# A change to a kernel

A Trainium2 kernel in Tile for eight cores. Each change is traced through the code before it is run; then its result is given, and at the end why.

## The inputs

From the reference program:

~~~python
kernel_name = 'mk_decoder_postln_d1_seqx_r4_ecc4c3'
~~~

The reference program's inputs, by name, type and shape, before any split over the cores:

~~~text
x: bfloat16 [32, 256, 256]
ctx_1024: bfloat16 [32, 120, 256]
fside_1xSxS2_0: bfloat16 [1, 256, 120]
L0_attn_Wq: bfloat16 [256, 256]
L0_attn_Wk: bfloat16 [16, 256]
L0_attn_Wv: bfloat16 [16, 256]
L0_xattn_W1: bfloat16 [256, 256]
L0_xattn_b1: bfloat16 [256]
L0_xattn_W2: bfloat16 [256, 256]
L0_xattn_b2: bfloat16 [256]
L0_ffn_Wg: bfloat16 [8, 256]
L0_ffn_W1: bfloat16 [8, 1024, 256]
L0_ffn_b1: bfloat16 [8, 1024]
L0_ffn_Wo: bfloat16 [256, 512]
L0_ffn_bo: bfloat16 [256]
~~~

## The kernel

This version passes the check below.

~~~python
import heapq
import concourse.bass as bass
import concourse.tile as tile
from concourse import mybir
BF = mybir.dt.bfloat16
F32 = mybir.dt.float32
ALU = mybir.AluOpType
ACTF = mybir.ActivationFunctionType
AX = mybir.AxisListType
ALL = [list(range(8))]
GROUPS = [[0, 1], [2, 3]]
TGS = [2 * len(bs) for bs in GROUPS]
NVS = [2 * t + 7 for t in TGS]
GOF = {b: (g, 2 * i) for g, bs in enumerate(GROUPS) for i, b in enumerate(bs)}
MESH = ("core_a", "core_b", "hbm")
def input_shard_spec():
    return {
        "x": (MESH, None, None),
        "ctx_1024": (MESH, None, None),
        "L0_ffn_W1": (MESH, None, None),
        "L0_ffn_b1": (MESH, None),
    }
def kernel(tc, ins, outs):
    nc = tc.nc
    x, ctxd, fside = ins["x"], ins["ctx_1024"], ins["fside_1xSxS2_0"]
    out = outs[0]
    from contextlib import ExitStack
    with ExitStack() as es:
        cp = es.enter_context(tc.sbuf_pool(name="cp", bufs=1))
        wp = es.enter_context(tc.sbuf_pool(name="wp", bufs=2))
        sp = es.enter_context(tc.sbuf_pool(name="sp", bufs=4))
        ps = es.enter_context(tc.psum_pool(name="ps", bufs=4))
        po = es.enter_context(tc.psum_pool(name="po", bufs=1))
        pm = es.enter_context(tc.psum_pool(name="pm", bufs=1))
        MT = ["m0"]
        x_n = [cp.tile([128, 2, 256], BF, name=f"x_n{b}") for b in range(4)]
        for b in range(4):
            nc.sync.dma_start(out=x_n[b][:], in_=x[b].rearrange("(p t) d -> p t d", t=2))
        wq_n = cp.tile([128, 2, 256], BF, name="wq_n")
        nc.scalar.dma_start(out=wq_n[:], in_=ins["L0_attn_Wq"].rearrange("(t p) d -> p t d", p=128))
        wkv_n = cp.tile([32, 256], BF, name="wkv_n")
        nc.scalar.dma_start(out=wkv_n[0:16, :], in_=ins["L0_attn_Wk"][:, :])
        nc.scalar.dma_start(out=wkv_n[16:32, :], in_=ins["L0_attn_Wv"][:, :])
        w1x = cp.tile([128, 2, 256], BF, name="w1x")
        nc.sync.dma_start(out=w1x[:], in_=ins["L0_xattn_W1"].rearrange("(t p) d -> p t d", p=128))
        w2x = cp.tile([128, 2, 256], BF, name="w2x")
        nc.sync.dma_start(out=w2x[:], in_=ins["L0_xattn_W2"].rearrange("(t p) d -> p t d", p=128))
        ctx_n = cp.tile([120, 4, 256], BF, name="ctx_n")
        nc.sync.dma_start(out=ctx_n[:], in_=ctxd.rearrange("b j d -> j b d"))
        fs = cp.tile([128, 2, 120], BF, name="fs")
        nc.sync.dma_start(out=fs[:], in_=fside[0].rearrange("(p t) j -> p t j", t=2))
        w1f = cp.tile([128, 8, 256], BF, name="w1f")
        nc.sync.dma_start(out=w1f[:], in_=ins["L0_ffn_W1"][0].rearrange("(k p) d -> p k d", p=128))
        wo_n = cp.tile([128, 2, 512], BF, name="wo_n")
        nc.sync.dma_start(out=wo_n[:], in_=ins["L0_ffn_Wo"].rearrange("(t p) d -> p t d", p=128))
        wg_n = cp.tile([8, 256], BF, name="wg_n")
        nc.sync.dma_start(out=wg_n[:], in_=ins["L0_ffn_Wg"][:, :])
        b1x = cp.tile([128, 2], BF, name="b1x")
        b2x = cp.tile([128, 2], BF, name="b2x")
        with nc.allow_non_contiguous_dma(reason="bias columns"):
            nc.sync.dma_start(out=b1x[:], in_=ins["L0_xattn_b1"].rearrange("(t p) -> p t", p=128))
            nc.sync.dma_start(out=b2x[:], in_=ins["L0_xattn_b2"].rearrange("(t p) -> p t", p=128))
        bo_b = cp.tile([128, 256], BF, name="bo_b")
        nc.sync.dma_start(out=bo_b[:], in_=ins["L0_ffn_bo"][:].partition_broadcast(128))
        ident = cp.tile([128, 128], BF, name="ident")
        nc.gpsimd.memset(ident[:], 0.0)
        nc.gpsimd.affine_select(out=ident[:], in_=ident[:], pattern=[[-1, 128]], compare_op=ALU.not_equal,
                                fill=1.0, base=0, channel_multiplier=1)
        negh = cp.tile([128, 8], F32, name="negh")
        nc.gpsimd.memset(negh[:], -0.5)
        mask = cp.tile([128, 8], F32, name="mask")
        nc.gpsimd.memset(mask[:], 1.0)
        nc.gpsimd.affine_select(out=mask[:], in_=mask[:], pattern=[[-16, 8]], compare_op=ALU.is_ge,
                                fill=0.0, base=0, channel_multiplier=1)
        nc.gpsimd.affine_select(out=mask[:], in_=mask[:], pattern=[[16, 8]], compare_op=ALU.is_ge,
                                fill=0.0, base=15, channel_multiplier=-1)
        upper = cp.tile([128, 128], BF, name="upper")
        nc.gpsimd.memset(upper[:], 1.0)
        nc.gpsimd.affine_select(out=upper[:], in_=upper[:], pattern=[[1, 128]], compare_op=ALU.is_gt,
                                fill=0.0, base=0, channel_multiplier=-1)
        ones = cp.tile([128, 128], BF, name="ones")
        nc.gpsimd.memset(ones[:], 1.0)
        one8 = cp.tile([128, 8], F32, name="one8")
        nc.gpsimd.memset(one8[:], 1.0)
        iota8 = cp.tile([128, 8], F32, name="iota8")
        nc.gpsimd.iota(iota8[:], pattern=[[1, 8]], base=0, channel_multiplier=0,
                       allow_small_or_imprecise_dtypes=True)
        iota512 = cp.tile([128, 8], F32, name="iota512")
        nc.gpsimd.iota(iota512[:], pattern=[[512, 8]], base=0, channel_multiplier=0,
                       allow_small_or_imprecise_dtypes=True)
        iotat = cp.tile([1, max(NVS)], F32, name="iotat")
        nc.gpsimd.iota(iotat[:], pattern=[[128, max(NVS)]], base=0, channel_multiplier=0,
                       allow_small_or_imprecise_dtypes=True)
        Xs = [nc.dram_tensor(f"Xs{g}", [8 * 512 + 128, 258], BF).ap() for g in range(2)]
        Ys = nc.dram_tensor("Ys", [NVS[0] * 128, 512], BF).ap()
        Cs = [nc.dram_tensor(f"Cs{g}", [TGS[g] * 256, 512], BF).ap() for g in range(2)]
        xg = [cp.tile([128, NVS[g], 258], BF, name=f"xg{g}") for g in range(2)]
        I32 = mybir.dt.int32
        nc.vector.memset(xg[0][:], 0.0)
        nc.gpsimd.memset(xg[0][:].bitcast(I32)[:, :, 128:129], 1 << 20)
        xs = [[cp.tile([128, 2, 258], BF, name=f"xs{b}_{k}") for k in range(2)] for b in range(4)]
        for b in range(4):
            for k in range(2):
                nc.gpsimd.memset(xs[b][k][:, :, 255:256], 1.0)
                nc.gpsimd.iota(xs[b][k][:].bitcast(I32)[:, :, 128:129], pattern=[[256, 2]],
                               base=256 * GOF[b][1] + k, channel_multiplier=2)
        def T(dst, src):
            nc.tensor.transpose(dst, src, ident[0:src.shape[0], 0:src.shape[0]])
        xT = [cp.tile([128, 2, 256], BF, name=f"xT{b}") for b in range(4)]
        def xpose(b):
            p = pm.tile([128, 2, 256], BF, name="p_t", tag=MT[0])
            for kt in range(2):
                for t in range(2):
                    T(p[:, kt, t * 128:(t + 1) * 128], x_n[b][:, t, kt * 128:(kt + 1) * 128])
            nc.vector.tensor_copy(xT[b][:], p[:])
        xpose(0)
        MT[0] = "m1"
        wqT = cp.tile([128, 2, 256], BF, name="wqT")
        p = pm.tile([128, 2, 256], BF, name="p_t", tag=MT[0])
        for kt in range(2):
            for mt in range(2):
                T(p[:, kt, mt * 128:(mt + 1) * 128], wq_n[:, mt, kt * 128:(kt + 1) * 128])
        nc.vector.tensor_copy(wqT[:], p[:])
        MT[0] = "m0"
        wvT = cp.tile([128, 2, 16], BF, name="wvT")
        wkr = cp.tile([128, 2, 8, 16], BF, name="wkr")
        p = pm.tile([128, 2, 32], BF, name="p_t", tag=MT[0])
        for kt in range(2):
            T(p[:, kt, :], wkv_n[:, kt * 128:(kt + 1) * 128])
        for kt in range(2):
            nc.vector.tensor_copy(wkr[:, kt], p[:, kt, 0:16].unsqueeze(1).to_broadcast([128, 8, 16]))
        nc.vector.tensor_copy(wvT[:], p[:, :, 16:32])
        qT = [cp.tile([128, 2, 256], BF, name=f"qT{b}") for b in range(4)]
        kT = [wp.tile([128, 8, 256], BF, name="kT", bufs=4) for b in range(4)]
        va = [cp.tile([128, 2, 17], BF, name=f"va{b}") for b in range(4)]
        def qkv(b):
            if b > 0:
                xpose(b)
            yield
            p = pm.tile([128, 2, 256], F32, name="p_t", tag=MT[0])
            for mt in range(2):
                for kt in range(2):
                    nc.tensor.matmul(p[:, mt, :], wqT[:, kt, mt * 128:(mt + 1) * 128], xT[b][:, kt, :],
                                     start=kt == 0, stop=kt == 1)
            nc.scalar.copy(qT[b][:], p[:])
            yield
            p = pm.tile([128, 256], F32, name="p_t", tag=MT[0])
            for kt in range(2):
                nc.tensor.matmul(p[:], wkr[:, kt].rearrange("p a b -> p (a b)"), xT[b][:, kt, :],
                                 start=kt == 0, stop=kt == 1)
            kr = wp.tile([128, 256], BF, name="kr")
            nc.vector.tensor_copy(kr[:], p[:])
            if b == 0:
                for j in range(8):
                    nc.vector.tensor_scalar(kT[b][:, j, :], kr[:], mask[:, j:j + 1], None, ALU.mult)
            else:
                nc.gpsimd.tensor_tensor(kT[b][:], kr[:].unsqueeze(1).to_broadcast([128, 8, 256]),
                                        mask[:].unsqueeze(2).to_broadcast([128, 8, 256]), ALU.mult)
            nc.gpsimd.memset(va[b][:, :, 16:17], 1.0)
            yield
            p = pm.tile([128, 2, 16], F32, name="p_t", tag=MT[0])
            for t in range(2):
                for kt in range(2):
                    nc.tensor.matmul(p[:, t, :], xT[b][:, kt, t * 128:(t + 1) * 128], wvT[:, kt, :],
                                     start=kt == 0, stop=kt == 1)
            nc.vector.tensor_copy(va[b][:, :, 0:16], p[:])
        def ln(z, outp, last=None):
            st = sp.tile([128, 2, 6], F32, name="st")
            mv = sp.tile([128, 2, 2], F32, name="mv")
            for t in range(2):
                nc.vector.bn_stats(st[:, t, :], z[:, t, :])
                nc.vector.bn_aggr(mv[:, t, :], st[:, t, :])
            rs = sp.tile([128, 2], F32, name="rs")
            ve = sp.tile([128, 2], F32, name="ve")
            nc.vector.tensor_scalar(ve[:], mv[:, :, 1], 1e-5, None, ALU.add)
            nc.gpsimd.tensor_tensor(rs[:], ve[:], negh[:, 0:2], ALU.pow)
            n = 256 if last is None else 255
            for t in range(2):
                nc.vector.tensor_scalar(outp[:, t, 0:n], z[:, t, 0:n], mv[:, t, 0:1], rs[:, t:t + 1],
                                        ALU.subtract, ALU.mult)
            if last is not None:
                for t in range(2):
                    nc.gpsimd.tensor_scalar(last[:, t:t + 1], z[:, t, 255:256], mv[:, t, 0:1], rs[:, t:t + 1],
                                            ALU.subtract, ALU.mult)
        x1 = [cp.tile([128, 2, 256], BF, name=f"x1_{b}") for b in range(4)]
        def attention(b):
            o = [po.tile([128, 16, 17], F32, name=f"o{t}", tag=f"o{t}") for t in range(2)]
            def pv(j, Ps):
                for mt in range(2):
                    for t in range(2):
                        for kt in range(2):
                            nc.tensor.matmul(o[t][:, mt * 8 + j, :], Ps[kt][:, mt, t * 128:(t + 1) * 128],
                                             va[b][:, kt, :], start=kt == 0, stop=kt == 1)
            prev = None
            for j in range(8):
                Ps = []
                for kt in range(2):
                    s = ps.tile([128, 2, 256], F32, name="s", tag="s")
                    nc.tensor.matmul(s[:], kT[b][:, j, kt * 128:(kt + 1) * 128], qT[b][:], start=True, stop=True)
                    P = wp.tile([128, 2, 256], BF, name="P", bufs=6)
                    nc.scalar.activation(P[:], s[:], ACTF.Exp, scale=0.25)
                    Ps.append(P)
                    if kt == 1 and prev is not None:
                        pv(j - 1, prev)
                    yield
                prev = Ps
            pv(7, prev)
            yield
            z = wp.tile([128, 2, 256], F32, name="z1", tag="z", bufs=4)
            for t in range(2):
                r = sp.tile([128, 16], F32, name="r16")
                nc.vector.reciprocal(r[:], o[t][:, :, 16])
                nc.vector.tensor_tensor(z[:, t, :].rearrange("p (h d) -> p h d", d=16), o[t][:, :, 0:16],
                                        r[:].unsqueeze(2).to_broadcast([128, 16, 16]), ALU.mult)
                nc.gpsimd.tensor_tensor(z[:, t, :], z[:, t, :], x_n[b][:, t, :], ALU.add)
            yield
            ln(z, x1[b])
        G = cp.tile([128, 2, 480], BF, name="G")
        mb = cp.tile([128, 4, 2, 120], F32, name="mb")
        def xprep():
            w2T = cp.tile([128, 2, 256], BF, name="w2T")
            p = pm.tile([128, 2, 256], BF, name="p_t", tag=MT[0])
            for kt in range(2):
                for mt in range(2):
                    T(p[:, kt, mt * 128:(mt + 1) * 128], w2x[:, mt, kt * 128:(kt + 1) * 128])
            nc.vector.tensor_copy(w2T[:], p[:])
            yield
            wcT = cp.tile([128, 2, 256], BF, name="wcT")
            p = pm.tile([128, 2, 256], F32, name="p_t", tag=MT[0])
            for it in range(2):
                for m in range(2):
                    nc.tensor.matmul(p[:, it, :], w1x[:, m, it * 128:(it + 1) * 128], w2T[:, m, :],
                                     start=m == 0, stop=m == 1)
            nc.vector.tensor_copy(wcT[:], p[:])
            yield
            wc = cp.tile([128, 2, 256], BF, name="wc")
            p = pm.tile([128, 2, 256], F32, name="p_t", tag=MT[0])
            for ot in range(2):
                for m in range(2):
                    nc.tensor.matmul(p[:, ot, :], w2T[:, m, ot * 128:(ot + 1) * 128], w1x[:, m, :],
                                     start=m == 0, stop=m == 1)
            nc.vector.tensor_copy(wc[:], p[:])
            yield
            bc = cp.tile([128, 2], F32, name="bc")
            p = pm.tile([128, 2], F32, name="p_t", tag=MT[0])
            for ot in range(2):
                for m in range(2):
                    nc.tensor.matmul(p[:, ot:ot + 1], w2T[:, m, ot * 128:(ot + 1) * 128], b1x[:, m:m + 1],
                                     start=m == 0, stop=m == 1)
            nc.vector.tensor_tensor(bc[:], p[:], b2x[:], ALU.add)
            bcr = cp.tile([128, 2, 128], BF, name="bcr")
            nc.vector.tensor_copy(bcr[:], bc[:].unsqueeze(2).to_broadcast([128, 2, 128]))
            yield
            ctxT = cp.tile([128, 2, 480], BF, name="ctxT")
            for kt in range(2):
                p = pm.tile([128, 480], BF, name="p_t", tag=MT[0])
                for b in range(4):
                    T(p[:, b * 120:(b + 1) * 120], ctx_n[:, b, kt * 128:(kt + 1) * 128])
                nc.vector.tensor_copy(ctxT[:, kt, :], p[:])
            yield
            kpT = cp.tile([128, 2, 480], BF, name="kpT")
            for ot in range(2):
                p = pm.tile([128, 480], F32, name="p_t", tag=MT[0])
                for kt in range(2):
                    nc.tensor.matmul(p[:], wcT[:, kt, ot * 128:(ot + 1) * 128], ctxT[:, kt, :],
                                     start=kt == 0, stop=kt == 1)
                nc.vector.tensor_scalar(kpT[:, ot, :], p[:], bc[:, ot:ot + 1], None, ALU.add)
            yield
            for it in range(2):
                p = pm.tile([128, 480], F32, name="p_t", tag=MT[0])
                for ot in range(2):
                    nc.tensor.matmul(p[:], wc[:, ot, it * 128:(it + 1) * 128], kpT[:, ot, :],
                                     start=ot == 0, stop=ot == 1)
                nc.vector.tensor_scalar(G[:, it, :], p[:], 1.0 / 16, None, ALU.mult)
            yield
            p = pm.tile([128, 4, 120], F32, name="p_t", tag=MT[0])
            for ot in range(2):
                nc.tensor.matmul(p[:].rearrange("p b j -> p (b j)"), bcr[:, ot, :], kpT[:, ot, :],
                                 start=ot == 0, stop=ot == 1)
            for t in range(2):
                nc.vector.scalar_tensor_tensor(mb[:, :, t, :], p[:], 1.0 / 16,
                                               fs[:, t, :].unsqueeze(1).to_broadcast([128, 4, 120]),
                                               ALU.mult, ALU.add)
        wall = cp.tile([128, 8, 2048], BF, name="wall")
        wgT = cp.tile([128, 2, 8], BF, name="wgT")
        woT = cp.tile([128, 4, 256], BF, name="woT")
        def fprep():
            w1c = cp.tile([128, 8, 256], BF, name="w1c")
            nc.gpsimd.tensor_tensor(w1c[:], w1f[:], w1f[:, :, 255:256].to_broadcast([128, 8, 256]), ALU.subtract)
            mine = cp.tile([128, 2, 1024], BF, name="mine")
            for kt in range(2):
                p = pm.tile([128, 8, 128], BF, name="p_t", tag=MT[0])
                for k in range(8):
                    T(p[:, k, :], w1c[:, k, kt * 128:(kt + 1) * 128])
                nc.vector.tensor_copy(mine[:, kt, :], p[:].rearrange("p a b -> p (a b)"))
                yield
            nc.sync.dma_start(out=mine[127:128, 1, :], in_=ins["L0_ffn_b1"][:, :])
            with tc.collective(replica_groups=ALL, shared_outs=[wall[:]], sems=1) as cc:
                (recv,) = cc.sems
                inc = cc.remote_dma_broadcast_einops(wall[:], mine[:].rearrange("p a b -> p (a b)"),
                                                     remote_sem=recv, repeat="R p f -> S p R f")
                cc.wait_inc(recv, inc, acquire=[wall[:]])
        def gprep():
            wgc = cp.tile([8, 256], BF, name="wgc")
            nc.gpsimd.tensor_tensor(wgc[:], wg_n[:], wg_n[:, 255:256].to_broadcast([8, 256]), ALU.subtract)
            p = pm.tile([128, 2, 8], BF, name="p_t", tag=MT[0])
            for kt in range(2):
                T(p[:, kt, :], wgc[:, kt * 128:(kt + 1) * 128])
            nc.vector.tensor_copy(wgT[:], p[:])
            yield
            p = pm.tile([128, 4, 256], BF, name="p_t", tag=MT[0])
            for k in range(4):
                for t in range(2):
                    T(p[:, k, t * 128:(t + 1) * 128], wo_n[:, t, k * 128:(k + 1) * 128])
            nc.vector.tensor_copy(woT[:], p[:])
        def transpose_tokens(dst, src):
            p = pm.tile([128, 2, 256], BF, name="p_t", tag=MT[0])
            for kt in range(2):
                for t in range(2):
                    T(p[:, kt, t * 128:(t + 1) * 128], src[:, t, kt * 128:(kt + 1) * 128])
            nc.vector.tensor_copy(dst[:], p[:])
        l255 = [cp.tile([128, 2], F32, name=f"l255_{b}") for b in range(4)]
        def xattn(b):
            x1T = wp.tile([128, 2, 256], BF, name="x1T")
            transpose_tokens(x1T, x1[b])
            p = pm.tile([128, 2, 120], F32, name="p_t", tag=MT[0])
            for t in range(2):
                for kt in range(2):
                    nc.tensor.matmul(p[:, t, :], x1T[:, kt, t * 128:(t + 1) * 128],
                                     G[:, kt, b * 120:(b + 1) * 120], start=kt == 0, stop=kt == 1)
            yield
            s2 = wp.tile([128, 2, 120], F32, name="s2")
            nm = sp.tile([128, 2], F32, name="nm")
            P2 = wp.tile([128, 2, 120], BF, name="P2")
            sm = sp.tile([128, 2], F32, name="sm")
            for t in range(2):
                nc.vector.tensor_tensor_reduce(s2[:, t, :], p[:, t, :], mb[:, b, t, :], -1.0, 3e38,
                                               ALU.add, ALU.min, nm[:, t:t + 1])
                nc.scalar.activation(P2[:, t, :], s2[:, t, :], ACTF.Exp, scale=-1.0, bias=nm[:, t:t + 1],
                                     accum_out=sm[:, t:t + 1])
            yield
            rm = sp.tile([128, 2], F32, name="rm")
            nc.vector.reciprocal(rm[:], sm[:])
            pt = pm.tile([120, 2, 128], BF, name="p_t", tag=MT[0])
            for t in range(2):
                T(pt[:, t, :], P2[:, t, :])
            P2T = wp.tile([120, 2, 128], BF, name="P2T")
            nc.vector.tensor_copy(P2T[:], pt[:])
            yield
            p = pm.tile([128, 2, 256], F32, name="p_t", tag=MT[0])
            for t in range(2):
                nc.tensor.matmul(p[:, t, :], P2T[:, t, :], ctx_n[:, b, :], start=True, stop=True)
            yield
            z = wp.tile([128, 2, 256], F32, name="z2", tag="z", bufs=4)
            for t in range(2):
                nc.vector.scalar_tensor_tensor(z[:, t, :], p[:, t, :], rm[:, t:t + 1], x1[b][:, t, :],
                                               ALU.mult, ALU.add)
            xsT = wp.tile([128, 2, 256], BF, name="xsT")
            ln(z, xs[b][0], last=l255[b])
            nc.vector.tensor_copy(xs[b][1][:, :, 0:255], xs[b][0][:, :, 0:255])
            yield
            transpose_tokens(xsT, xs[b][0])
            yield
            gate(b, xsT)
            rank(b)
            yield
            dispatch(b)
        x2b = [cp.tile([128, 2, 256], F32, name=f"x2b{b}") for b in range(4)]
        m8 = [cp.tile([128, TGS[g], 8], F32, name=f"m8_{g}") for g in range(2)]
        mi = [cp.tile([128, TGS[g], 8], mybir.dt.uint32, name=f"mi{g}") for g in range(2)]
        wts = [cp.tile([128, TGS[g], 2], F32, name=f"wts{g}") for g in range(2)]
        posi = [cp.tile([128, 2, TGS[g]], mybir.dt.uint32, name=f"posi{g}") for g in range(2)]
        erow = [cp.tile([1, NVS[g]], I32, name=f"erow{g}") for g in range(2)]
        ohall = [cp.tile([128, TGS[g], 8], BF, name=f"ohall{g}") for g in range(2)]
        emap = [cp.tile([1, NVS[g]], mybir.dt.int32, name=f"emap{g}") for g in range(2)]
        def gate(b, xsT):
            g, t0 = GOF[b]
            p = pm.tile([128, 2, 8], F32, name="p_t", tag=MT[0])
            for t in range(2):
                for kt in range(2):
                    nc.tensor.matmul(p[:, t, :], xsT[:, kt, t * 128:(t + 1) * 128], wgT[:, kt, :],
                                     start=kt == 0, stop=kt == 1)
            for t in range(2):
                nc.vector.max(m8[g][:, t0 + t, :], p[:, t, :])
                nc.vector.max_index(mi[g][:, t0 + t, :], m8[g][:, t0 + t, :], p[:, t, :])
        def rank(b):
            g, t0 = GOF[b]
            oh = wp.tile([128, 2, 2, 8], BF, name="oh")
            nc.vector.tensor_tensor(oh[:], iota8[:].unsqueeze(1).unsqueeze(1).to_broadcast([128, 2, 2, 8]),
                                    mi[g][:, t0:t0 + 2, 0:2].rearrange("p t k -> p k t").unsqueeze(3)
                                    .to_broadcast([128, 2, 2, 8]), ALU.is_equal)
            nc.vector.tensor_tensor(ohall[g][:, t0:t0 + 2, :], oh[:, 0], oh[:, 1], ALU.add)
            p = pm.tile([128, 2, 8], F32, name="p_t", tag=MT[0])
            nc.tensor.matmul(p[:].rearrange("p a b -> p (a b)"), upper[:],
                             ohall[g][:, t0:t0 + 2, :].rearrange("p a b -> p (a b)"),
                             start=True, stop=False, skip_group_check=True)
            for t in range(t0 + 1):
                lo = max(0, t + 1 - t0)
                nc.tensor.matmul(p[:, lo:, :], ones[:], ohall[g][:, t:t + 1, :].to_broadcast([128, 2 - lo, 8]),
                                 start=False, stop=t == t0, skip_group_check=True)
            slot = sp.tile([128, 2, 8], F32, name="slot")
            nc.vector.tensor_tensor(slot[:], p[:], iota512[:].unsqueeze(1).to_broadcast([128, 2, 8]), ALU.add)
            pr = sp.tile([128, 2, 2, 8], F32, name="pr")
            nc.vector.tensor_tensor(pr[:], oh[:], slot[:].unsqueeze(1).to_broadcast([128, 2, 2, 8]), ALU.mult)
            with nc.allow_low_precision(reason="small exact integers"):
                nc.vector.tensor_reduce(posi[g][:, :, t0:t0 + 2], pr[:], axis=AX.X, op=ALU.add)
            if g == 0:
                nc.gpsimd.tensor_copy(oh0[:, :, t0:t0 + 2, :], oh[:])
        scat = [[], []]
        oh0 = cp.tile([128, 2, TGS[0], 8], BF, name="oh0")
        posy = cp.tile([128, 2, TGS[0]], mybir.dt.uint32, name="posy")
        def gatherpos():
            TG = TGS[0]
            p = pm.tile([128, 8], F32, name="p_t", tag=MT[0])
            for t in range(TG):
                nc.tensor.matmul(p[:], ones[:], ohall[0][:, t, :], start=t == 0, stop=t == TG - 1)
            c0 = sp.tile([128, 8], F32, name="g0")
            nc.vector.tensor_scalar(c0[:], p[:], 63.5, 1073741824.0, ALU.add, ALU.add)
            cnt = sp.tile([128, 8], F32, name="g1")
            nc.vector.tensor_scalar(cnt[:], c0[:], -1073741824.0, None, ALU.add)
            inc = sp.tile([128, 8], F32, name="g2")
            nc.vector.tensor_tensor_scan(inc[:], one8[:], cnt[:], 0.0, ALU.mult, ALU.add)
            nc.vector.tensor_tensor(inc[:], inc[:], cnt[:], ALU.subtract)
            nc.vector.tensor_tensor(inc[:], inc[:], iota512[:], ALU.subtract)
            pr = sp.tile([128, 2, TG, 8], F32, name="g3", bufs=1)
            nc.vector.tensor_tensor(pr[:].rearrange("p k t e -> p (k t) e"), oh0[:].rearrange("p k t e -> p (k t) e"),
                                    inc[:].unsqueeze(1).to_broadcast([128, 2 * TG, 8]), ALU.mult)
            pf = sp.tile([128, 2, TG], F32, name="g4")
            nc.vector.tensor_reduce(pf[:], pr[:], axis=AX.X, op=ALU.add)
            nc.vector.tensor_tensor(posy[:], pf[:], posi[0][:], ALU.add)
        def dispatch(b):
            g, t0 = GOF[b]
            for t in range(2):
                for k in range(2):
                    d = nc.gpsimd.indirect_dma_start(
                        out=Xs[g][:, :],
                        out_offset=bass.IndirectOffsetOnAxis(ap=posi[g][:, k, t0 + t:t0 + t + 1], axis=0),
                        in_=xs[b][k][:, t, :], in_offset=None,
                        bounds_check=8 * 512 - 1, oob_is_err=False)
                    for o in scat[g]:
                        tc.declare_no_dep(d.ins, o, reason="slots of two pairs differ")
                    scat[g].append(d.ins)
        def tilemap(g):
            TG, NV = TGS[g], NVS[g]
            p = pm.tile([128, 8], F32, name="p_t", tag=MT[0])
            for t in range(TG):
                nc.tensor.matmul(p[:], ones[:], ohall[g][:, t, :], start=t == 0, stop=t == TG - 1)
            c0 = sp.tile([1, 8], F32, name="c0")
            nc.vector.tensor_scalar(c0[:], p[0:1, :], 63.5, 1073741824.0, ALU.add, ALU.add)
            cnt = sp.tile([1, 8], F32, name="cnt")
            nc.vector.tensor_scalar(cnt[:], c0[:], -1073741824.0, None, ALU.add)
            inc = sp.tile([1, 8], F32, name="inc")
            nc.vector.tensor_tensor_scan(inc[:], one8[0:1, :], cnt[:], 0.0, ALU.mult, ALU.add)
            ge = sp.tile([1, NV, 8], F32, name="ge", bufs=2)
            nc.vector.tensor_tensor(ge[:], iotat[:, 0:NV].unsqueeze(2).to_broadcast([1, NV, 8]),
                                    inc[:].unsqueeze(1).to_broadcast([1, NV, 8]), ALU.is_ge)
            ef = sp.tile([1, NV], F32, name="ef")
            nc.vector.tensor_reduce(ef[:], ge[:], axis=AX.X, op=ALU.add)
            nc.vector.tensor_scalar(emap[g][:], ef[:], 7.0, 2048.0, ALU.min, ALU.mult)
            gb = sp.tile([1, NV, 8], F32, name="gb", bufs=2)
            nc.vector.tensor_tensor(gb[:], ge[:], cnt[:].unsqueeze(1).to_broadcast([1, NV, 8]), ALU.mult)
            bf = sp.tile([1, NV], F32, name="bf")
            nc.vector.tensor_reduce(bf[:], gb[:], axis=AX.X, op=ALU.add)
            r0 = sp.tile([1, NV], F32, name="r0")
            nc.vector.scalar_tensor_tensor(r0[:], ef[:], 512.0, iotat[:, 0:NV], ALU.mult, ALU.add)
            r1 = sp.tile([1, NV], F32, name="r1")
            nc.vector.tensor_tensor(r1[:], r0[:], bf[:], ALU.subtract)
            nc.vector.tensor_scalar(erow[g][:], r1[:], 4096.0, None, ALU.min)
        def load(g, v):
            row = nc.values_load(erow[g][0:1, v:v + 1], engines=[mybir.EngineType.SP],
                                 min_val=0, max_val=4096,
                                 skip_runtime_bounds_check_because="the row is clamped to the spare tile")
            ld = nc.sync.dma_start(out=xg[g][:, v, :], in_=Xs[g][bass.ds(row, 128), :])
            for o in scat[g]:
                tc.add_manual_dep(ld.ins, o.name,
                                  mybir.DependencyInfo(mybir.DependencyClass.Sync, mybir.DependencyReason.DATA),
                                  reason="all scatters land first")
        def weights(g):
            TG = TGS[g]
            d = sp.tile([128, TG, 8], F32, name="d8")
            nc.vector.tensor_tensor(d[:], m8[g][:], m8[g][:, :, 0:1].to_broadcast([128, TG, 8]), ALU.subtract)
            eg = sp.tile([128, TG, 8], F32, name="eg")
            nc.scalar.activation(eg[:], d[:], ACTF.Exp)
            zs = sp.tile([128, TG], F32, name="zs")
            nc.vector.tensor_reduce(zs[:], eg[:], axis=AX.X, op=ALU.add)
            us = sp.tile([128, TG], F32, name="us")
            nc.vector.tensor_tensor(us[:], eg[:, :, 0], eg[:, :, 1], ALU.add)
            dn = sp.tile([128, TG], F32, name="dn")
            nc.vector.scalar_tensor_tensor(dn[:], zs[:], 1e-9, us[:], ALU.mult, ALU.add)
            rd = sp.tile([128, TG], F32, name="rd")
            nc.vector.reciprocal(rd[:], dn[:])
            nc.vector.scalar_tensor_tensor(wts[g][:], eg[:, :, 0:2], 0.5, rd[:].unsqueeze(2).to_broadcast([128, TG, 2]),
                                           ALU.mult, ALU.mult)
            sc = sp.tile([128, TG], F32, name="sc")
            nc.vector.tensor_tensor(sc[:], us[:], rd[:], ALU.mult)
            for bb, b in enumerate(GROUPS[g]):
                for t in range(2):
                    q = sc[:, 2 * bb + t:2 * bb + t + 1]
                    nc.vector.scalar_tensor_tensor(x2b[b][:, t, 0:255], bo_b[:, 0:255], q, xs[b][0][:, t, 0:255],
                                                   ALU.mult, ALU.add)
                    nc.vector.scalar_tensor_tensor(x2b[b][:, t, 255:256], bo_b[:, 255:256], q, l255[b][:, t:t + 1],
                                                   ALU.mult, ALU.add)
        wflat = wall[:].rearrange("p e f -> p (e f)")
        xgTs = {}
        def prep(items):
            p = ps.tile([128, 2, 2, 128], BF, name="pT", tag="s")
            xgT = wp.tile([128, 2, 2, 128], BF, name="xgT", bufs=3)
            for i, (g, v) in enumerate(items):
                for kt in range(2):
                    T(p[:, i, kt, :], xg[g][:, v, kt * 128:(kt + 1) * 128])
                xgTs[(g, v)] = xgT[:, i]
            nc.scalar.copy(xgT[:, 0:len(items)], p[:, 0:len(items)])
        def expert(g, v):
            xgT = xgTs.pop((g, v))
            h = [ps.tile([128, 512], F32, name=f"h{c}", tag="s") for c in range(2)]
            off = nc.values_load(emap[g][0:1, v:v + 1], engines=[mybir.EngineType.PE],
                                 min_val=0, max_val=7 * 2048,
                                 skip_runtime_bounds_check_because="the map is clamped to the last expert")
            for c in (1, 0):
                for kt in range(2):
                    w0 = kt * 1024 + c * 512
                    nc.tensor.matmul(h[c][:], xgT[:, kt, :],
                                     wflat[:, w0:w0 + 7 * 2048 + 512][:, bass.ds(off, 512)],
                                     start=kt == 0, stop=kt == 1)
            th = wp.tile([128, 512], BF, name="th")
            nc.scalar.activation(th[:], h[1][:], ACTF.Tanh, scale=0.5)
            u = wp.tile([128, 512], BF, name="u", bufs=4)
            nc.vector.scalar_tensor_tensor(u[:], th[:], 1.0, h[0][:], ALU.add, ALU.mult)
            if g == 0:
                nc.sync.dma_start(out=Ys[v * 128:(v + 1) * 128, :], in_=u[:])
                return
            d = nc.gpsimd.indirect_dma_start(
                out=Cs[g][:, :],
                out_offset=bass.IndirectOffsetOnAxis(ap=xg[g][:].bitcast(I32)[:, v, 128:129], axis=0),
                in_=u[:], in_offset=None, bounds_check=TGS[g] * 256 - 1, oob_is_err=False)
            for o in cscat[g]:
                tc.declare_no_dep(d.ins, o, reason="every pair has a row of its own")
            cscat[g].append(d.ins)
        cscat = [[], []]
        res = [cp.tile([128, 2, 256], BF, name=f"res{b}") for b in range(4)]
        every = [wp.tile([128, 8, 512], BF, name="every", bufs=2) for b in range(4)]
        def combine(b):
            g, t0 = GOF[b]
            z = wp.tile([128, 2, 256], F32, name="z3", tag="z", bufs=4)
            for t in range(2):
                tt = t0 + t
                c = wp.tile([128, 2, 512], BF, name="cg", bufs=3)
                if g == 0:
                    for k in range(2):
                        nc.gpsimd.indirect_dma_start(
                            out=c[:, k, :], out_offset=None, in_=Ys[:, :],
                            in_offset=bass.IndirectOffsetOnAxis(ap=posy[:, k, tt:tt + 1], axis=0),
                            bounds_check=NVS[0] * 128 - 1, oob_is_err=False)
                else:
                    ld = nc.sync.dma_start(out=c[:], in_=Cs[g].rearrange("(t p k) d -> t p k d", p=128, k=2)[tt])
                for o in cscat[g] if g else ():
                    tc.add_manual_dep(ld.ins, o.name,
                                      mybir.DependencyInfo(mybir.DependencyClass.Sync, mybir.DependencyReason.DATA),
                                      reason="all rows land first")
                gt = ps.tile([128, 4, 128], F32, name="gt", tag="s")
                for k in range(2):
                    dg = wp.tile([128, 128], BF, name="dg", bufs=4)
                    nc.vector.tensor_scalar(dg[:], ident[:], wts[g][:, tt, k:k + 1], None, ALU.mult)
                    for m in range(4):
                        nc.tensor.matmul(gt[:, m, :], c[:, k, m * 128:(m + 1) * 128], dg[:],
                                         start=(k == 0 and m == 0), stop=k == 1, skip_group_check=True)
                gts = wp.tile([128, 4, 128], BF, name="gts")
                nc.scalar.copy(gts[:], gt[:])
                p = pm.tile([128, 256], F32, name="p_t", tag=MT[0])
                for k in range(4):
                    nc.tensor.matmul(p[:], gts[:, k, :], woT[:, k, :], start=k == 0, stop=k == 3)
                nc.vector.tensor_tensor(z[:, t, :], p[:], x2b[b][:, t, :], ALU.add)
            ln(z, res[b])
            with tc.collective(replica_groups=ALL, shared_outs=[every[b][:]], sems=1) as cc:
                (recv,) = cc.sems
                inc = cc.remote_dma_broadcast_einops(every[b][:], res[b][:].rearrange("p a b -> p (a b)"),
                                                     remote_sem=recv, repeat="R p f -> S p R f")
                cc.wait_inc(recv, inc, acquire=[every[b][:]])
        def store(b):
            nc.sync.dma_start(out=out.rearrange("(r b) (p t) d -> b p r (t d)", b=4, t=2)[b], in_=every[b][:])
        def each(fn, *args):
            for a in args:
                fn(*a)
                yield
        def chain(*gens):
            for gen in gens:
                yield from gen
        def merge(*streams):
            heap = [(t, i, dt, gen, tag) for i, (gen, t, dt, tag) in enumerate(streams)]
            heapq.heapify(heap)
            while heap:
                t, i, dt, gen, tag = heapq.heappop(heap)
                if tag:
                    MT[0] = tag
                if next(gen, 0) is None:
                    heapq.heappush(heap, (t + dt, i, dt, gen, tag))
        def run(gen, tag):
            MT[0] = tag
            for _ in gen:
                pass
        def loads(g):
            for v in range(NVS[g]):
                load(g, v)
        def zfill():
            for g in range(2):
                for c in range(3):
                    nc.sync.dma_start(out=Xs[g][c * 1408:(c + 1) * 1408].rearrange("(p v) d -> p (v d)", p=128),
                                      in_=xg[0][:, 0:11, :].rearrange("p v d -> p (v d)"))
        def moe():
            items = [(0, v) for v in range(NVS[0])] + [(1, v) for v in range(NVS[1])]
            pairs = [items[i:i + 2] for i in range(0, len(items), 2)]
            prep(pairs[0])
            for i, pair in enumerate(pairs):
                if i + 1 < len(pairs):
                    prep(pairs[i + 1])
                for it in pair:
                    expert(*it)
                    if it == (0, 12):
                        MT[0] = "m0"
                        weights(0)
                        gatherpos()
                    if it == (1, 5):
                        MT[0] = "m0"
                        combine(0)
                    if it == (1, 8):
                        MT[0] = "m1"
                        combine(1)
                    if it == (1, 10):
                        weights(1)
        run(qkv(0), "m0")
        zfill()
        merge((attention(0), 0, .5, None), (attention(1), 9, .5, None), (attention(2), 18, .5, None),
              (attention(3), 27, .5, None),
              (qkv(1), 0.5, .9, "m1"), (qkv(2), 3, .9, "m0"), (xprep(), 5, .9, "m1"), (gprep(), 12, .9, "m1"),
              (qkv(3), 8, .9, "m0"), (fprep(), 8, 1, "m0"),
              (xattn(0), 11.1, 1.3, "m0"), (xattn(1), 20.1, 1.3, "m1"), (xattn(2), 29.1, 1.3, "m0"),
              (xattn(3), 38.1, 1.3, "m1"),
              (each(tilemap, (0,)), 33.1, 1, "m1"), (each(loads, (0,)), 33.2, 1, None))
        MT[0] = "m1"
        tilemap(1)
        loads(1)
        moe()
        MT[0] = "m0"
        combine(2)
        MT[0] = "m1"
        combine(3)
        for b in range(4):
            store(b)
~~~

## The check

Each version is built for the chip and then run in the instruction-level simulator with its race detector on. The run must end, and the outputs must be finite and agree with the reference within bounds. A version can fail by a data race, a semaphore race, a deadlock, NaN or inf, wrong values, a read of memory that it has not written, or a refusal by the build. The simulator fills memory that was never written with NaN and refuses most reads of bytes that still belong to an earlier tile. Tile gives a tile its slot at its first write; tiles of one tag take their slots in the order in which the code first writes them, while other ready work may be reordered; a deadlock over slots is found when the kernel is built.

## Change 1, to the kernel above

~~~diff
--- before.py
+++ after.py
@@ -131,7 +131,8 @@
             nc.vector.tensor_copy(wkr[:, kt], p[:, kt, 0:16].unsqueeze(1).to_broadcast([128, 8, 16]))
         nc.vector.tensor_copy(wvT[:], p[:, :, 16:32])
         qT = [cp.tile([128, 2, 256], BF, name=f"qT{b}") for b in range(4)]
-        kT = [wp.tile([128, 8, 256], BF, name="kT", bufs=4) for b in range(4)]
+        kT2 = [wp.tile([128, 2, 8, 256], BF, name="kT", tag="slot8k", bufs=4) for _ in range(2)]
+        kT = [kT2[b // 2][:, b % 2] for b in range(4)]
         va = [cp.tile([128, 2, 17], BF, name=f"va{b}") for b in range(4)]
         def qkv(b):
             if b > 0:
@@ -154,7 +155,7 @@
                 for j in range(8):
                     nc.vector.tensor_scalar(kT[b][:, j, :], kr[:], mask[:, j:j + 1], None, ALU.mult)
             else:
-                nc.gpsimd.tensor_tensor(kT[b][:], kr[:].unsqueeze(1).to_broadcast([128, 8, 256]),
+                nc.gpsimd.tensor_tensor(kT[b], kr[:].unsqueeze(1).to_broadcast([128, 8, 256]),
                                         mask[:].unsqueeze(2).to_broadcast([128, 8, 256]), ALU.mult)
             nc.gpsimd.memset(va[b][:, :, 16:17], 1.0)
             yield
@@ -527,7 +528,7 @@
             u = wp.tile([128, 512], BF, name="u", bufs=4)
             nc.vector.scalar_tensor_tensor(u[:], th[:], 1.0, h[0][:], ALU.add, ALU.mult)
             if g == 0:
-                nc.sync.dma_start(out=Ys[v * 128:(v + 1) * 128, :], in_=u[:])
+                ystore.append(nc.sync.dma_start(out=Ys[v * 128:(v + 1) * 128, :], in_=u[:]))
                 return
             d = nc.gpsimd.indirect_dma_start(
                 out=Cs[g][:, :],
@@ -537,8 +538,9 @@
                 tc.declare_no_dep(d.ins, o, reason="every pair has a row of its own")
             cscat[g].append(d.ins)
         cscat = [[], []]
+        ystore = []
         res = [cp.tile([128, 2, 256], BF, name=f"res{b}") for b in range(4)]
-        every = [wp.tile([128, 8, 512], BF, name="every", bufs=2) for b in range(4)]
+        every = [wp.tile([128, 8, 512], BF, name="every", tag="slot8k", bufs=4) for b in range(4)]
         def combine(b):
             g, t0 = GOF[b]
             z = wp.tile([128, 2, 256], F32, name="z3", tag="z", bufs=4)
@@ -615,14 +617,17 @@
                     prep(pairs[i + 1])
                 for it in pair:
                     expert(*it)
+                    if it == (0, NVS[0] - 1):
+                        with tc.issue_after(ystore[-1].ins):
+                            loads(1)
                     if it == (0, 12):
                         MT[0] = "m0"
                         weights(0)
                         gatherpos()
-                    if it == (1, 5):
+                    if it == (1, 3):
                         MT[0] = "m0"
                         combine(0)
-                    if it == (1, 8):
+                    if it == (1, 5):
                         MT[0] = "m1"
                         combine(1)
                     if it == (1, 10):
@@ -638,7 +643,6 @@
               (each(tilemap, (0,)), 33.1, 1, "m1"), (each(loads, (0,)), 33.2, 1, None))
         MT[0] = "m1"
         tilemap(1)
-        loads(1)
         moe()
         MT[0] = "m0"
         combine(2)
~~~

### Trace

1. The hunks, in the diff's order.
 - `kT2` replaces four `kT` tiles of [128, 8, 256] with two of [128, 2, 8, 256], in pool `wp`, tag `slot8k`, four slots. `kT[b]` becomes a view, `kT2[b // 2][:, b % 2]`.
 - In `qkv`, the GpSimd write goes to `kT[b]` without `[:]`.
 - In `expert`, the store into `Ys` is appended to `ystore`.
 - `ystore = []` is added, and `every` moves from its own tag with two slots to `slot8k`.
 - In `moe`, `loads(1)` is called after `expert(0, NVS[0] - 1)` under `tc.issue_after(ystore[-1].ins)`. `combine(0)` moves from (1, 5) to (1, 3), and `combine(1)` from (1, 8) to (1, 5).
 - The call `loads(1)` between `tilemap(1)` and `moe()` is removed.

2. Space of `slot8k`. A `kT2` tile takes 2·8·256·2 = 8192 bytes per partition, and an `every` tile 8·512·2 = 8192. Four slots make 32768 bytes. Before, `kT` took 4·4096 = 16384 and `every` 2·8192 = 16384, also 32768. The sum is unchanged.

3. Views of `kT`. `kT2[b // 2][:, b % 2]` has shape [128, 8, 256]. For b = 0 the vector writes go to `kT[b][:, j, :]`; for b = 1..3 GpSimd writes the whole view, SBUF to SBUF. `attention` reads `kT[b][:, j, kt * 128:(kt + 1) * 128]`, a [128, 128] operand whose partitions still come from dim 0. b = 0 and 1 share a tile but occupy elements 0..2047 and 2048..4095, so neither overwrites the other. Each half is written by its own `qkv(b)` before its attention uses it. The views are sound.

4. Slots of `slot8k`. First writes come in the order `kT2[0]` (qkv(0)), `kT2[1]` (qkv(2)), then `every[0]` to `every[3]`. Slots 0 and 1 hold the two `kT2` tiles and slots 2 and 3 take `every[0]` and `every[1]`. `every[2]` needs a slot whose readers are done: `kT2[0]` is last read in `attention(1)`, and `every[3]` needs `kT2[1]`, last read in `attention(3)`. Does either wait on something later? Both attentions finish in the `merge` before `moe()`, while `combine(2)` and `combine(3)` come after `moe()`. No later store needs to free a slot for them, so no cycle forms. Since peers write these bytes, the receiver must be ready first; `shared_outs=[every[b][:]]` and `acquire=[every[b][:]]` name the tile to the collective, which has ready signals for its peers.

5. Names in the new `moe` line. `ystore` is bound in `kernel` before `moe()` is called, and `expert` looks it up when called. At it = (0, 14) the list has 15 entries. `ystore[-1]` is the result of `nc.sync.dma_start`, and `.ins` is used on such results already (`ld.ins`). `issue_after` adds an edge on SP to instructions traced there; the register load and the DMA of `load` both run on SP. Their sources `erow[1]` and `Xs[1]` are complete in program order: `tilemap(1)` and the scatters precede `moe()`. The edge points at an earlier store, so it closes no cycle by itself.

6. The earlier `combine` calls. `TGS = [4, 4]`, so `NVS = [15, 15]`. `combine(0)` at (1, 3) reads `wts[0]`, `x2b[0]` and `posy`, made after (0, 12), and `Ys`, whose last rows are stored by `expert(0, 14)`. All are earlier in program order, so its gathers follow those writes. `combine(1)` at (1, 5) reads the same sources. Both precede `weights(1)` at (1, 10), which they do not need.

7. The moved `loads(1)`: who reads `xg[1]`, and when? `items` is (0,0)..(0,14),(1,0)..(1,14), thirty entries in fifteen pairs. Since 15 is odd, pair 6 is (0,12),(0,13), pair 7 is (0,14),(1,0), and pair 8 is (1,1),(1,2). The loop calls `prep(pairs[i + 1])` before it runs the experts of pair i.
 - i = 0: `prep(pairs[0])` ran before the loop; `prep(pairs[1])` handles (0,2),(0,3). Only `xg[0]` is read.
 - i = 6: `prep(pairs[7])` runs `T(p[:, i, kt, :], xg[g][:, v, kt * 128:(kt + 1) * 128])` for (0,14) and then for (1,0). The latter reads `xg[1][:, 0, 0:256]`.
 - i = 7: `prep(pairs[8])` reads `xg[1][:, 1]` and `xg[1][:, 2]`. Only afterwards does `expert(0, 14)` run, and only then does `loads(1)` write `xg[1]`.
 - i = 8: `prep(pairs[9])` is the first one after the loads.

8. Is any other line an earlier writer of `xg[1]`? `nc.vector.memset(xg[0][:], 0.0)` and the GpSimd memset of column 128 both name `xg[0]`. `zfill` reads `xg[0]` and writes `Xs`. The only writer of `xg[1]` is `nc.sync.dma_start(out=xg[g][:, v, :], ...)` in `load(1, v)`. In the old order that call stood before `moe()`, so the transposes had a producer. In the new order three tiles, v = 0, 1 and 2, are transposed before any write of `xg[1]`.

9. Can scheduling restore the order? Dependencies come from the access history in program order. A read with no prior write has no producer to wait for, and the later load becomes a write after that read. The transposes cannot be made to follow the loads. Moreover `xg[1]` has no slot before its first write, so the read meets a tile without written bytes. The read itself comes before any output of experts (1,0), (1,1) and (1,2).

10. Forecast. Tag sharing, the views, the `ystore` edge and the earlier combines hold. The misplaced `loads(1)` is certain on every schedule and core: the prefetch by one pair, with an odd tile count, reads `xg[1]` at i = 6 and i = 7 ahead of its only writer. The expected failure is a read of never-written memory. NaN downstream, or a builder refusal over the unplaced tile, is the lesser alternative.

Verdict before the run: it reads memory that it has not written, or goes out of bounds (chance of passing: 3 in 100).

### Result

The version produced NaN or inf.

~~~text
concourse.bass_interp.WorkerFailure: Worker process crashed during simulation: 1 (exit code 1), 2 (exit code 1), 3 (exit code 1), 4 (exit code 1), 5 (exit code 1), 6 (exit code 1), 7 (exit code 1), 8 (exit code 1)
Worker 1 raised bass_rust.NonfiniteError: pT_1775 has 32768 nan elements, 50%
(The other workers' errors are in this exception's `raised`, and on stderr.)
~~~

## Trying a fix

Steps 7 and 8 found it: `pT` holds 128·2·2·128 = 65536 elements, and the 32768 NaN, 50%, match item (1,0) in `prep(pairs[7])`, ahead of the moved `loads(1)`. The loads must be traced before that prep; after `expert(0, 11)` is the latest such place.

~~~diff
--- before.py
+++ after.py
@@ -618,5 +618,5 @@
                 for it in pair:
                     expert(*it)
-                    if it == (0, NVS[0] - 1):
+                    if it == (0, NVS[0] - 4):
                         with tc.issue_after(ystore[-1].ins):
                             loads(1)
~~~

NVS[0] - 4 is 11, the second item of pair 5, so all fifteen loads precede `prep(pairs[7])` in the trace and its transposes of (1,0) wait for `load(1, 0)`. The edge now points at the twelfth store, which needs nothing from `xg[1]`, so no cycle forms. No space is added. What remains is what the NaN hid: the collectives into `slot8k`, whose `every[2]` and `every[3]` reuse the `kT2` slots, and the earlier combines. Chance of passing: 87 in 100.

The patched version passed the check.

The run confirms that loading before `prep(pairs[7])` removes the NaN and that the shared `slot8k` and the earlier combines pass the check; the patched version was not run on a chip. The patch cures the fault. It gives up part of the delay: the loads are tied to the store of (0, 11) instead of (0, 14), so the store of (0, 14) no longer precedes them by that edge. The edge itself was not tested alone.

## Why change 1 failed

The order is read off the code, and the deciding rule is how Tile tracks accesses: in program order a read traced before the only write of its bytes has no producer, and the write becomes one that waits for the read. That the bytes then read as NaN is the stated check. In the first kernel `loads(1)` stood before `moe()`, so every `prep` of group 1 followed its writer.

A chip would be harmed too: `expert(1, 0)` would compute from whatever bytes lay in `xg[1]`, then scatter under row numbers loaded later. Rows with wrong values would reach `Cs[1]`, and `expert(1, 1)` and `expert(1, 2)` would do the same.

The trace in hindsight. Step 7 decided it, with step 8 naming the only writer; the recount of the pairs and of `NVS` agrees.

Step 6 is false in one place: "`combine(1)` at (1, 5) reads the same sources". It reads `x2b[1]`, not `x2b[0]`; `weights(0)` writes both, so its conclusion holds.

Step 10 calls "NaN downstream" the "lesser alternative", but the run reported NaN, in `pT`. The verdict's kind, a read of unwritten memory, missed the reported kind in the same way.

Step 9's "no slot before its first write" does not by itself give the outcome; how the builder placed the early read is not printed. The result settles that the build accepted it. The error names `pT`, ahead of any expert of group 1, so the run did not show NaN passing on into those experts. The pass of the patched version also clears, in the simulator only, the shared `slot8k` tag and the earlier combines.

To carry over. When loads are moved later into a loop that prefetches by one step, list the first prefetch that reads the loaded tile, including a pair that crosses a group boundary when the count is odd, and check that the load stands before it.
